# A change to a kernel

A Trainium2 kernel in raw Bass. Each change is traced through the code before it is run; then its result is given, and at the end why.

## The kernel

This version passes the check below. Parts that the changes do not touch are left out, as marked.

~~~python
from contextlib import ExitStack
import concourse.bass as bass
from concourse import mybir
F32 = mybir.dt.float32
F32R = mybir.dt.float32r
BF16 = mybir.dt.bfloat16
I32 = mybir.dt.int32
U32 = mybir.dt.uint32
ALU = mybir.AluOpType
ACT = mybir.ActivationFunctionType
AX_X = mybir.AxisListType.X
P = 128
# ... lines 13 to 17 left out
def wait_apart(engine, semaphore, value, passed):
    engine.wait_ge(semaphore, value)
    engine.sem_inc(passed, 1)
def reciprocal_sqrt(pool, out, variance, var_eps, scratch, step, count, done, passed):
    pool.tensor_scalar(var_eps, variance, EPS, None, ALU.add).then_inc(step, 1)
    wait_apart(pool, step, count + 1, passed)
    pool.tensor_scalar(out.bitcast(I32), var_eps.bitcast(I32), -0.5, RSQRT_MAGIC, ALU.mult, ALU.add).then_inc(step, 1)
    n = 2
    for i in range(NEWTON_STEPS):
        wait_apart(pool, step, count + n, passed)
        pool.tensor_tensor(scratch, var_eps, out, ALU.mult).then_inc(step, 1)
        wait_apart(pool, step, count + (n + 1), passed)
        pool.tensor_tensor(scratch, scratch, out, ALU.mult).then_inc(step, 1)
        wait_apart(pool, step, count + (n + 2), passed)
        pool.tensor_scalar(scratch, scratch, -0.5, 1.5, ALU.mult, ALU.add).then_inc(step, 1)
        wait_apart(pool, step, count + (n + 3), passed)
        last = pool.tensor_tensor(out, out, scratch, ALU.mult)
# ... lines 35 to 38 left out
def build_decoder(nc, x, ctx_t, wq_t, bq, wk_t, bk, wv_t, bv, wo_t, bo, slopes,
                  ssm_kernel, ssm_d, router_t, gate_up, down, out):
    B, T, E = x.shape
    H = slopes.shape[0]
    DH = E // H
    TT = T // P
    EC = E // P
    NT = B * TT
    HPC = P // DH
    Q_SCALE = DH ** -0.5
    SH = ssm_kernel.shape[0]
    SD = T // SH
    NE = router_t.shape[1]
    FI = down.shape[1]
# ... lines 53 to 55 left out
    with ExitStack() as whole:
        def sem(name):
            return whole.enter_context(nc.semaphore(name))
        def sbuf(name, shape, dt=F32, scope=whole):
            return scope.enter_context(nc.sbuf_tensor(name, shape, dt))
        def psum(name, shape, scope):
            return scope.enter_context(nc.psum_tensor(name, shape, F32))
        passed = sem("passed")
        ident = sbuf("ident", [P, P])
        all_stats = sbuf("all_stats", [P, NT, 6])
        all_moments = sbuf("all_moments", [P, NT, 2])
        all_rstd = sbuf("all_rstd", [P, NT])
        var_eps = sbuf("var_eps", [P, NT])
# ... lines 69 to 79 stand in the diff
        ctx_view = ctx_t.rearrange("(m p) n -> p m n", p=P)
        x1_rows = nc.dram_tensor("x1_rows", [B * T, E], F32)
        x1_tiles = x1_rows.rearrange("(n p) e -> p n e", p=P)
        kernel_pad = nc.dram_tensor("kernel_pad", [SH, P + E], F32)
        N_TOK = B * T
        TOP = 2
        N_TILES = TOP * N_TOK // P + NE
        TOKEN, BACK, SCORE, PAIR_ROW = 0, 1, 2, 4
        NO_ROW = 1.0e6
        TABLE_ROWS = NE * N_TOK + NE * P
        row_table = nc.dram_tensor("row_table", [TABLE_ROWS, PAIR_ROW], F32)
        xn_rows = nc.dram_tensor("xn_rows", [N_TOK, E], F32)
        with ExitStack() as scope:
            def sb(name, shape, dt=F32):
                return sbuf(name, shape, dt, scope)
            WEIGHT_BUFS = 2
# ... lines 96 to 106 stand in the diff
            moments = sb("moments", [P, TT, 2])
            rstd = sb("rstd", [P, TT])
            x_mid = [sb(f"x_mid{i}", [P, TT, E]) for i in range(2)]
            wo = [sb(f"wo_{part}", [P, EC, E], F32R) for part in ("hi", "lo")]
            bq_col = sb("bq_col", [P, EC])
            bk_col = sb("bk_col", [P, EC])
            bv_row = sb("bv_row", [P, E])
# ... lines 114 to 139 stand in the diff
            stack_load = [sem(f"stack_load{r}") for r in range(HPC)]
            w_load = [sem(f"w_in_load{i}") for i in range(WEIGHT_BUFS)]
            w_hi_ready = sem("w_hi_ready")
            w_ready = sem("w_ready")
            small_load = sem("small_load")
            kernel_store = sem("kernel_store")
            free_row_step = sem("free_row_step")
            free_rows_store = sem("free_rows_store")
            consts = sem("consts")
            alibi_step = sem("alibi_step")
# ... lines 150 to 159 left out
            q_done = sem("q_done")
            q_kept = sem("q_kept")
            k_done = sem("k_done")
# ... lines 163 to 170 stand in the diff
            x1_aggregated = sem("x1_aggregated")
            x1_moments = sem("x1_moments")
            x1_rstd_step = sem("x1_rstd_step")
            scores_ready = sem("scores_ready")
            max_ready = sem("max_ready")
            probs_ready = sem("probs_ready")
            probs_t_ready = sem("probs_t_ready")
            probs_t_kept = [sem(f"probs_t_kept{i}") for i in range(2)]
            pv_ready = sem("pv_ready")
            inv_ready = sem("inv_ready")
            o_kept = sem("o_kept")
            def after(k, par):
                return (k, 1) if par == 0 else (k + 1, 0)
            def before(k, par):
                return (k, 0) if par == 1 else (k - 1, 1)
            def batch(k, par):
                return k * 2 + par
# ... lines 188 to 196 stand in the diff
                emit(0, 0, False, True)
                with eng.Fori(0, B // 2 - 1) as k:
                    emit(k, 1, True, True)
                    emit(k + 1, 0, True, True)
                emit(B // 2 - 1, 1, True, False)
            block = scope.enter_context(nc.Block())
            @block.sync
            def _(sp):
# ... lines 205 to 210 left out
                def store_x1(k, par):
                    b = batch(k, par)
# ... lines 213 to 216 left out
                n = 0
                for src in (wq_t, wk_t, wv_t, wo_t):
# ... lines 219 to 226 stand in the diff
                sp.wait_ge(free_row_step, 2)
                sp.dma_start(row_table.rearrange("(p k) c -> p k c", p=P), free_rows[:]).then_inc(free_rows_store, 16)
                sp.wait_ge(kernel_ready, 3)
                sp.dma_start(kernel_pad[:, :], kernel_row[:]).then_inc(kernel_store, 16)
                with sp.Fori(2, B // 2) as k:
                    for par in range(2):
                        store_x1(k - 2, par)
                        load_x(k, par)
                for par in range(2):
                    store_x1(B // 2 - 2, par)
                sp.wait_ge(v_done, B * TT)
                sp.wait_ge(bias_added, B * TT)
                for r in range(HPC):
                    sp.wait_ge(stack_load[r], B * STACK_LOADS)
                for par in range(2):
                    sp.wait_ge(x1_stored[par], GB // 2 * 16)
                sp.wait_ge(free_rows_store, 16)
                sp.dma_start(ctx_g[:], ctx_view[:, :, 0:GB * T]).then_inc(ctx_load, 16)
# ... lines 245 to 247 left out
                for par in range(2):
                    sp.wait_ge(x1_stored[par], B // 2 * 16)
                sp.wait_ge(kernel_store, 16)
            @block.gpsimd
            def _(pool):
                pool.memset(ident[:], 0.0).then_inc(consts, 1)
# ... lines 254 to 256 left out
                pool.iota(dist_i[:], pattern=[[-1, T + P]], base=P, channel_multiplier=1).then_inc(consts, 1)
                pool.memset(kernel_row[:, 0:P], 0.0).then_inc(kernel_ready, 1)
                pool.memset(free_rows[:], 0.0).then_inc(free_row_step, 1)
                pool.wait_ge(free_row_step, 1)
                pool.memset(free_rows[:, :, BACK:BACK + 1], NO_ROW).then_inc(free_row_step, 1)
                def rstd_of(k, par):
                    wait_apart(pool, moments_ready, batch(k, par) * TT + TT, passed)
                    reciprocal_sqrt(pool, rstd[:], moments[:, :, 1], var_eps[:, 0:TT], newton[:, 0:TT], rstd_step,
                                    batch(k, par) * RSTD_OPS, rstd_ready, passed)
                def add_output_bias(k, par):
                    b = batch(k, par)
                    pool.wait_ge(small_load, 16 * 7)
                    wait_apart(pool, xn_ready, b * TT + TT, passed)
                    if not (isinstance(k, int) and k == 0):
                        wait_apart(pool, x1_stored[par], k * 16, passed)
                        wait_apart(pool, x1_stats, b * TT - TT, passed)
# ... lines 273 to 275 left out
                def stack(k, par, r, q_part):
                    b = batch(k, par)
                    wait_apart(pool, q_kept if q_part else k_kept, b * (2 * EC) + 2 * EC, passed)
                    if not is_first(k, par):
                        wait_apart(pool, scores_ready, head(k, par, r * EC) + EC - H, passed)
                    to, parts = (q_stack, (q_hi, q_lo, q_hi)) if q_part else (k_stack, (k_hi, k_hi, k_lo))
                    for n, part in enumerate(parts):
                        pool.dma_start(to[n * DH:n * DH + DH, r, :, :], part[r * DH:r * DH + DH, :, :])\
# ... lines 284 to 287 left out
                rstd_of(0, 1)
                add_output_bias(0, 0)
                for r in range(HPC):
                    for q_part in (True, False):
                        stack(0, 0, r, q_part)
                def step(k, par, has_before, has_after):
                    for i in range(H):
                        if has_before and has_after and i == 1:
                            rstd_of(*after(k, par))
                        if has_after and i == 7:
                            add_output_bias(*after(k, par))
                        if has_after and i in STACK_SLOTS:
                            stack(*after(k, par), *STACK_ORDER[STACK_SLOTS.index(i)])
                steps(pool, step)
                pool.wait_ge(x1_moments, GB)
                reciprocal_sqrt(pool, all_rstd[:, 0:GT], all_moments[:, 0:GT, 1], var_eps[:, 0:GT], newton[:, 0:GT],
                                x1_rstd_step, 0, x1_rstd, passed)
            @block.tensor
            def _(pe):
                def x_transposes(k, par, bank_read, read):
                    b = batch(k, par)
                    pe.wait_ge(xn_ready, b * TT + TT)
                    for half in range(2):
                        if bank_read is not None:
# ... lines 312 to 333 left out
                def token_rows(rows, w, tt, piece):
                    for e in (2 * piece, 2 * piece + 1):
                        for x_part, w_part in PARTS:
                            last = pe.matmul(ps_proj[:, tt, :], rows[x_part][:, e, tt * P:tt * P + P], w[w_part][:, e, :],
# ... lines 338 to 340 left out
                def v_rows(k, par, tt, piece):
                    if piece == 0:
                        pe.wait_ge(k_kept, batch(k, par) * (2 * EC) + (4 * tt + 4))
# ... lines 344 to 363 stand in the diff
                def scores(k, par, h):
                    b = batch(k, par)
# ... lines 366 to 368 left out
                    if not is_first(k, par, h):
# ... lines 370 to 374 left out
                def probs_transposes(k, par, h):
                    pe.wait_ge(probs_ready, head(k, par, h) + 1)
                    if not is_first(k, par, h):
                        pe.wait_ge(probs_t_kept[h % 2], batch(k, par) * (H // 2) + h // 2)
                    for jt in range(TT):
                        for tt in range(TT):
# ... lines 381 to 398 stand in the diff
                    for h in range(H):
                        if h + 2 < H:
# ... lines 401 to 408 stand in the diff
                        if has_after and h == O_SLOTS[-1]:
                            if has_before:
# ... lines 411 to 413 left out
                        if has_after:
                            for n in range(4):
                                if h == Q_SLOTS[n]:
                                    q_or_k(*nxt, n // 2, n % 2, wq, q_done)
                                if h == K_SLOTS[n]:
                                    q_or_k(*nxt, n // 2, n % 2, wk, k_done)
# ... lines 420 to 429 stand in the diff
                    pe.wait_ge(w_ready, halves)
                    for n in range(4):
                        q_or_k(0, 0, n // 2, n % 2, w, done)
                pe.wait_ge(w_ready, 6)
                for n in range(4):
                    v_rows(0, 0, n // 2, n % 2)
                pe.wait_ge(w_ready, 8)
# ... lines 437 to 444 stand in the diff
            def _(dve):
                def token_stats(k, par):
# ... lines 447 to 449 left out
                def token_moments(k, par):
                    wait_apart(dve, stats_ready, batch(k, par) * TT + TT, passed)
                    for tt in range(TT):
                        dve.bn_aggr(moments[:, tt, :], stats[:, tt, :]).then_inc(moments_ready, 1)
                def normalise(k, par, tt):
                    dve.wait_ge(rstd_ready, batch(k, par) + 1)
                    dve.tensor_scalar(xn[:, tt, :], x_in[par][:, tt, :], moments[:, tt, 0:1], rstd[:, tt:tt + 1],
                                      ALU.subtract, ALU.mult).then_inc(xn_ready, 1)
                def keep_t_lo(k, par, to, kept):
                    for half in range(2):
                        dve.wait_ge(kept, batch(k, par) * 4 + (2 * half + 1))
                        dve.tensor_tensor(to[1][:, 2 * half:2 * half + 2, :],
                                          ps_proj[:, half, :].rearrange("p (c t) -> p c t", t=T),
                                          to[0][:, 2 * half:2 * half + 2, :], ALU.subtract).then_inc(kept, 1)
                def keep_q_lo(k, par, half):
                    n = batch(k, par) * (2 * EC) + half * 4
                    for c in range(2):
                        f = 2 * half + c
                        dve.wait_ge(q_kept, n + (2 + c))
                        dve.scalar_tensor_tensor(q_lo[:, f, :], ps_proj[:, half, c * T:c * T + T], bq_col[:, f:f + 1],
                                                 q_hi[:, f, :], ALU.add, ALU.subtract).then_inc(q_kept, 1)
                def keep_k_lo(k, par, half):
                    n = batch(k, par) * (2 * EC) + half * 4
                    for c in range(2):
                        f = 2 * half + c
                        dve.wait_ge(k_kept, n + (2 + c))
                        dve.scalar_tensor_tensor(k_lo[:, f, :], ps_proj[:, half, c * T:c * T + T], bk_col[:, f:f + 1],
                                                 k_hi[:, f, :], ALU.add, ALU.subtract).then_inc(k_kept, 1)
                def keep_v(k, par, tt):
                    dve.wait_ge(v_done, batch(k, par) * TT + (tt + 1))
                    dve.tensor_tensor(v[par][:, tt, :], ps_proj[:, tt, :], bv_row[:], ALU.add).then_inc(v_kept, 1)
                def head_alibi(k, par, h):
                    if not is_first(k, par, h):
                        dve.wait_ge(max_ready, head(k, par, h) - 1)
                    dve.tensor_scalar(alibi[h % 2][:], dist_neg[:], slope_scaled[:, HEADS[h]:HEADS[h] + 1], None,
                                      ALU.mult).then_inc(alibi_ready, 1)
                def score_max(k, par, h):
                    g = head(k, par, h)
                    if not is_first(k, par, h):
                        dve.wait_ge(probs_ready, g - 1)
                    dve.wait_ge(alibi_ready, g + 1)
                    wait_apart(dve, scores_ready, g + 1, passed)
                    for tt in range(TT):
                        last = dve.tensor_tensor_reduce(neg_scores[h % 2][:, tt, :], ps_scores[h % 2][:, tt, :],
                                                        alibi[h % 2][:, P - P * tt:P - P * tt + T], -Q_SCALE, 3e38,
                                                        ALU.add, ALU.min, neg_max[par][:, h, tt:tt + 1])
                    last.then_inc(max_ready, 1)
# ... lines 497 to 515 stand in the diff
                    dve.wait_ge(bias_added, b * TT + TT)
                    dve.tensor_tensor(x_mid[par][:, tt, :], ps_proj[:, tt, :], x_mid[par][:, tt, :],
                                      ALU.add).then_inc(x1_ready, 1)
                def x1_statistics(k, par):
                    b = batch(k, par)
# ... lines 521 to 523 left out
                    wait_apart(dve, x1_stats, b * TT + TT, passed)
# ... lines 525 to 528 left out
                def step(k, par, has_before, has_after):
                    prev, nxt = before(k, par), after(k, par)
                    for h in range(H):
# ... lines 532 to 535 left out
                        if h + 1 < H:
                            score_max(k, par, h + 1)
                        elif has_after:
                            score_max(*nxt, 0)
                        if h + 2 < H:
                            head_alibi(k, par, h + 2)
# ... lines 542 to 550 stand in the diff
                            x1_statistics(*prev)
                        if has_after:
                            if h == 0 and has_before:
# ... lines 554 to 571 left out
                def split_lo(n):
                    w, half = halves[n]
                    dve.wait_ge(w_hi_ready, n + 1)
                    dve.tensor_tensor(w[1][:, 2 * half:2 * half + 2, :], w_in[n % WEIGHT_BUFS][:],
                                      w[0][:, 2 * half:2 * half + 2, :], ALU.subtract).then_inc(w_ready, 1)
# ... lines 577 to 585 left out
                dve.tensor_copy(dist[:], dist_i[:]).then_inc(alibi_step, 1)
                dve.wait_ge(alibi_step, 1)
                dve.tensor_scalar(dist_neg[:], dist[:], -1.0, None, ALU.mult).then_inc(alibi_step, 1)
                dve.wait_ge(alibi_step, 2)
                dve.tensor_tensor(dist_neg[:], dist_neg[:], dist[:], ALU.min).then_inc(alibi_step, 1)
                dve.tensor_scalar(slope_scaled[:], slope_row[:], 1 / Q_SCALE, None, ALU.mult).then_inc(alibi_step, 1)
# ... lines 592 to 601 left out
                split_lo(6)
                split_lo(7)
                dve.wait_ge(alibi_step, 4)
# ... lines 605 to 616 stand in the diff
            @block.scalar
            def _(act):
                def keep_t_hi(k, par, to, done, kept):
                    for half in range(2):
                        act.wait_ge(done, batch(k, par) * 2 + (half + 1))
                        if half:
                            act.wait_ge(kept, batch(k, par) * 4 + 2)
                        act.activation(to[0][:, 2 * half:2 * half + 2, :], ps_proj[:, half, :], ACT.Copy)\
                            .then_inc(kept, 1)
                def keep_q_hi(k, par, half):
                    act.wait_ge(q_done, batch(k, par) * 2 + (half + 1))
                    if half == 0 and not is_first(k, par):
                        for r in range(HPC):
                            act.wait_ge(stack_load[r], batch(k, par) * STACK_LOADS)
                    if half:
                        act.wait_ge(q_kept, batch(k, par) * (2 * EC) + 4)
# ... lines 633 to 636 left out
                def keep_k_hi(k, par, half):
                    act.wait_ge(k_done, batch(k, par) * 2 + (half + 1))
                    if half == 0 and not is_first(k, par):
                        for r in range(HPC):
                            act.wait_ge(stack_load[r], batch(k, par) * STACK_LOADS)
                    if half:
                        act.wait_ge(k_kept, batch(k, par) * (2 * EC) + 4)
                    for c in range(2):
                        f = 2 * half + c
                        act.activation(k_hi[:, f, :], ps_proj[:, half, c * T:c * T + T], ACT.Identity,
                                       bias=bk_col[:, f:f + 1]).then_inc(k_kept, 1)
                def exponentials(k, par, h):
                    g = head(k, par, h)
                    act.wait_ge(max_ready, g + 1)
                    if not is_first(k, par, h):
                        act.wait_ge(probs_t_ready, g - 1)
# ... lines 653 to 666 stand in the diff
                        if h == 0 and has_before and H - 1 not in VECTOR_HEADS:
# ... lines 668 to 679 stand in the diff
                            if has_after and h == Q_SLOTS[2 * half + 1]:
                                keep_q_hi(*nxt, half)
                            if has_after and h == K_SLOTS[2 * half + 1]:
                                keep_k_hi(*nxt, half)
                for dst, src in ((bq_col, bq), (bk_col, bk)):
                    act.dma_start(dst[:], src).then_inc(small_load, 16)
                for dst, src in ((bv_row, bv), (bo_row, bo), (slope_row, slopes)):
                    act.dma_start(dst[:], src.partition_broadcast(P)).then_inc(small_load, 16)
                act.dma_start(d_col[:], ssm_d.rearrange("(h o) -> h o", o=1)).then_inc(small_load, 16)
                act.dma_start(kernel_row[:, P:], ssm_kernel).then_inc(small_load, 16)
# ... lines 690 to 696 stand in the diff
                split_hi(1)
                keep_t_hi(0, 0, xn_t, xt_done, xt_kept)
                split_hi(2)
# ... lines 700 to 705 left out
                for half in range(2):
                    keep_k_hi(0, 0, half)
# ... lines 708 to 717 stand in the diff
        def pair_segments():
            segments = [(0, 0, 0, SD)]
            for d in range(1, SD // 2):
                segments += [(d * SD, 0, d, SD - d), (d * SD + SD - d, SD - d, 0, d)]
            return segments + [(SD // 2 * SD, 0, SD // 2, SD // 2)]
# ... lines 723 to 730 stand in the diff
            prods = [sb(f"prods{i}", [P, EC, GB, SD, SD]) for i in range(2)]
            xn_g = [sb(f"xn_g{i}", [P, TT, E]) for i in range(2)]
            ps_y = [psum(f"ps_y{i}", [P, EC, E], scope) for i in range(2)]
# ... lines 734 to 760 left out
            def _(sp):
                for g in range(2):
                    if g:
                        sp.wait_ge(pairs_ready, SH)
                        sp.dma_start(ctx_g[:], ctx_view[:, :, GB * T:]).then_inc(ctx_load, 16)
                    with sp.Fori(0, SH // TAP_BUFS) as k:
                        for r in range(TAP_BUFS):
                            sp.wait_ge(y_ready, k * TAP_BUFS + (g * SH + r + 1 - TAP_BUFS + Y_START))
# ... lines 769 to 771 left out
            def _(pool):
                def form_pairs(g, k, par):
                    pool.wait_ge(y_ready, k * 2 + (g * SH + par + 1 - 2 + Y_START))
# ... lines 775 to 779 left out
                def fold(g, k, par):
                    wait_apart(pool, prods_ready, k * 2 + (g * SH + par + 1 + PRODS_START), passed)
# ... lines 782 to 800 left out
            def _(pe):
# ... lines 802 to 812 left out
                def convolve(g, k, r):
# ... lines 814 to 816 left out
                    pe.wait_ge(tap_load[r], k * 16 + (g * (SH // TAP_BUFS) * 16 + 16))
# ... lines 818 to 824 left out
                for g in range(2):
# ... lines 826 to 830 left out
                    pe.wait_ge(c_xt_kept, (g + 1) * GB + XT_START)
# ... lines 832 to 834 left out
                    pe.wait_ge(z_ready, (g + 1) * SH + Z_START)
# ... lines 836 to 856 left out
            def _(dve):
# ... lines 858 to 862 left out
                def normalise(g, k, par):
                    n = k * 2 + (par + g * GB)
                    dve.wait_ge(c_xt_done, n + (1 - 2 + XT_DONE_START))
                    for tt in range(TT):
                        t = n * TT + tt
                        dve.tensor_scalar(xn_g[par][:, tt, :], row(x_res, t), all_moments[:, ds(t, 1), 0], all_rstd[:, ds(t, 1)],
                                          ALU.subtract, ALU.mult).then_inc(c_xn, 1)
# ... lines 870 to 885 left out
                def add_up(g, k, par):
                    wait_apart(dve, folded, k * 2 + (par + g * SH + 1), passed)
# ... lines 888 to 890 left out
                for g in range(2):
# ... lines 892 to 905 left out
                    dve.wait_ge(c_xt_kept, (g + 1) * GB + XT_START)
# ... lines 907 to 921 left out
        N_BATCHES = NT // BATCH
        ROUNDS = N_BATCHES // 2
# ... lines 924 to 930 stand in the diff
            def sb(name, shape, dt=F32):
# ... lines 932 to 938 stand in the diff
            def sb_in(part, name, shape, dt=F32):
                return sbuf(name, shape, dt, part)
            with ExitStack() as routing:
                xn_c = [sb_in(routing, f"xn_c{i}", [P, E]) for i in range(2 * BATCH)]
                w_half = [sb_in(routing, f"w_half{i}", [P, 2, 2 * FI]) for i in range(2)]
# ... lines 944 to 995 left out
            w_load = sem("w_load")
# ... lines 997 to 1073 left out
            def split_lo(eng, half, e):
                lo, hi = [w[:, ds(e, 1), 2 * half:2 * half + 2, :].rearrange("p o c f -> p (o c) f")
                          for w in (w_gu_lo, w_gu_hi)]
                eng.tensor_tensor(lo, w_half[half][:], hi, ALU.subtract).then_inc(w_gu_ready[half], 1)
# ... lines 1078 to 1081 left out
            def _(sp):
                sp.dma_start(w_router[:], router_t.rearrange("(c p) n -> p c n", p=P)).then_inc(router_load, 16)
                for e in range(NE):
# ... lines 1085 to 1089 left out
                    sp.dma_start(w_down[:, e, :, :], down[e].rearrange("(c p) n -> p c n", p=P)).then_inc(w_load, 16)
# ... lines 1091 to 1100 left out
                def load_pairs(kk, r, last):
                    n = tile_no(kk, r)
                    if not first_round(kk):
                        wait_apart(sp, y_ready, n + 1 - RING + Y_START, passed)
                        wait_apart(sp, pair_load[r], kk * 16, passed)
                    first = sp.value_load(tile_row_i[0:1, ds(n, 1)], min_val=0, max_val=TABLE_ROWS - P)
                    sp.dma_start(pair_row[r][:], row_table[ds(first, P), :]).then_inc(pair_load[r], 16)
# ... lines 1108 to 1111 left out
            def _(pool):
# ... lines 1113 to 1131 left out
                def scatter_pairs(k, par, last):
                    wait_apart(pool, pair_rows_ready, batch_no(k, par) + 1, passed)
# ... lines 1134 to 1139 left out
                def route_step(k, par, last):
                    if not (first_round(k) and par == 0):
                        e = batch_no(*batch_before(k, par))
                        wait_apart(pool, w_gu_hi_ready, e * 2 + 2, passed)
# ... lines 1144 to 1148 left out
                def gather(kk, r):
                    n = tile_no(kk, r)
                    wait_apart(pool, take_ready, n + 1, passed)
                    if not (first_round(kk) and r < BUFS):
                        wait_apart(pool, st_done, n + 1 - BUFS, passed)
# ... lines 1154 to 1157 left out
                def tile_step(kk, r, last):
                    if exists(last, r, AHEAD):
                        gather(*at(kk, r, AHEAD))
                    wait_apart(pool, y_ready, tile_no(kk, r) + 1 + Y_START, passed)
                    if not (first_round(kk) and r == 0):
                        wait_apart(pool, y_scattered[(r - 1) % BUFS], turn(kk, r - 1) * 16 + 16, passed)
# ... lines 1164 to 1174 left out
            def _(pe):
# ... lines 1176 to 1264 left out
                pe.wait_ge(w_load, 16 * NE)
# ... lines 1266 to 1273 left out
            def _(act):
                act.sem_inc(nt_kept, NT_START)
                act.sem_inc(y_ready, Y_START)
                def split_hi(e):
                    act.wait_ge(x2_stored, e * 16 + 16)
                    for half in range(2):
                        act.wait_ge(w_half_load[half], e * 16 + 16)
                        act.activation(w_gu_hi[:, ds(e, 1), 2 * half:2 * half + 2, :].rearrange("p o c f -> p (o c) f"),
                                       w_half[half][:], ACT.Copy).then_inc(w_gu_hi_ready, 1)
# ... lines 1283 to 1285 left out
                def route_step(k, par, last):
                    for i in range(BATCH):
# ... lines 1288 to 1292 left out
                        act.dma_start(xn_view[:, ds(t, 1), :], xn_c[buf][:].unsqueeze(1)).then_inc(n_stored[buf], 16)
# ... lines 1294 to 1483 left out
def kernel(x, ctx_2048, L0_attn_Wq, L0_attn_bq, L0_attn_Wk, L0_attn_bk, L0_attn_Wv, L0_attn_bv,
# ... lines 1485 to 1489 left out
    B, T, E = x.shape
# ... lines 1491 to 1514 left out
~~~

## The check

Each version is built for the chip and then run in the instruction-level simulator with its race detector on. The run must end, and the outputs must be finite and agree with the reference within bounds. A version can fail by a data race, a semaphore race, a deadlock, NaN or inf, wrong values, a read of memory that it has not written, or a refusal by the build. The simulator fills memory that was never written with NaN and refuses most reads of bytes that still belong to an earlier tile. The race detector takes semaphore waits and drains, with what follows from them, as order. Queue order serves between TensorE's matmuls and transposes, except in the row-tile case below; on another engine it does not order a compute instruction's write after an earlier compute instruction's read, whatever the distance. It also counts as data races, when nothing orders them, two engines on one PSUM bank and 32-partition quadrant, reads included; two matmuls from different row tiles of one tiling mode into one bank and quadrant; and two Pool instructions in which different Q7 cores both read or both write the same 16 partitions, the cores being counted from each operand's start partition. A wait on an engine's compute instruction covers its earlier compute instructions. Most reads of SBUF or PSUM bytes last written under another tensor's name are refused, padding included.

## Change 1, to the kernel above

~~~diff
--- before.py
+++ after.py
@@ -69,11 +69,13 @@
         newton = sbuf("newton", [P, NT])
         GB = B // 2
         GT = GB * TT
+        FC = FI // P
         with ExitStack() as last_of_all:
+            w_down = sbuf("w_down", [P, NE, FC, E], scope=last_of_all)
             w_gu_hi = sbuf("w_gu_hi", [P, NE, EC, 2 * FI], F32R, scope=last_of_all)
         with ExitStack() as later:
+            ctx_g = sbuf("ctx_g", [P, EC, GB * T], scope=later)
             x_res = sbuf("x_res", [P, NT, E], scope=later)
-            ctx_g = sbuf("ctx_g", [P, EC, GB * T], scope=later)
         x1_load = [sem(f"x1_load{g}") for g in range(2)]
         ctx_load = sem("ctx_load")
         x1_rstd = sem("x1_rstd")
@@ -96,11 +98,9 @@
             wq, wk, wv = [[sb(f"{name}_{part}", [P, EC, E], F32R) for part in ("hi", "lo")]
                           for name in ("wq", "wk", "wv")]
             xn_t = [sb(f"xn_t_{part}", [P, EC, T], F32R) for part in ("hi", "lo")]
-            w_in = [sb(f"w_in{i}", [P, 2, E]) for i in range(WEIGHT_BUFS)]
             q_hi, q_lo, k_hi, k_lo = [sb(name, [P, EC, T], F32R) for name in ("q_hi", "q_lo", "k_hi", "k_lo")]
             x_in = [sb(f"x_in{i}", [P, TT, E]) for i in range(2)]
             xn = sb("xn", [P, TT, E])
-            free_rows = sb("free_rows", [P, TABLE_ROWS // P, PAIR_ROW])
             x1_stats_of = sb("x1_stats_of", [P, TT, 6])
             x1_moments_of = sb("x1_moments_of", [P, TT, 2])
             stats = sb("stats", [P, TT, 6])
@@ -114,26 +114,30 @@
             bo_row = sb("bo_row", [P, E])
             slope_row = sb("slope_row", [P, H])
             slope_scaled = sb("slope_scaled", [P, H])
-            dist_i = sb("dist_i", [P, T + P], I32)
-            dist = sb("dist", [P, T + P])
             dist_neg = sb("dist_neg", [P, T + P])
             alibi = [sb(f"alibi{i}", [P, T + P]) for i in range(2)]
-            kernel_row = sb("kernel_row", [SH, P + E])
             d_col = sb("d_col", [SH, 1])
             q_stack = sb("q_stack", [3 * DH, HPC, EC, T], F32R)
             k_stack = sb("k_stack", [3 * DH, HPC, EC, T], F32R)
             v = [sb(f"v{i}", [P, TT, E]) for i in range(2)]
             neg_scores = [sb(f"neg_scores{i}", [P, TT, T]) for i in range(2)]
             probs = [sb(f"probs{i}", [P, TT, T]) for i in range(2)]
-            probs_t = [sb(f"probs_t{i}", [P, TT, T]) for i in range(2)]
+            with ExitStack() as at_start:
+                w_in = [sbuf(f"w_in{i}", [P, 2, E], scope=at_start) for i in range(WEIGHT_BUFS)]
+                free_rows = sbuf("free_rows", [P, TABLE_ROWS // P, PAIR_ROW], scope=at_start)
+                dist_i = sbuf("dist_i", [P, T + P], I32, scope=at_start)
+                dist = sbuf("dist", [P, T + P], scope=at_start)
+            kernel_row = sb("kernel_row", [SH, P + E])
+            probs_t = [sb(f"probs_t{i}", [P, TT, T]) for i in range(2 * HPC)]
+            inv_b = sb("inv_b", [P, HPC, T])
             neg_max = [sb(f"neg_max{i}", [P, H, TT]) for i in range(2)]
             row_sum = [sb(f"row_sum{i}", [P, TT, H]) for i in range(2)]
             inv_sum = sb("inv_sum", [P, TT, H])
-            o_norm = sb("o_norm", [P, TT, E])
+            o_norm = sb("o_norm", [P, HPC, T])
             o_t = [sb(f"o_t_{part}", [P, EC, T], F32R) for part in ("hi", "lo")]
             ps_scores = [psum(f"ps_scores{i}", [P, TT, T], scope) for i in range(2)]
             ps_probs_t = [psum(f"ps_probs_t{i}", [P, TT, T], scope) for i in range(2)]
-            ps_o = psum("ps_o", [P, TT, E], scope)
+            ps_o = psum("ps_o", [P, HPC, T], scope)
             ps_proj = psum("ps_proj", [P, 2, E], scope)
             x_load = [sem(f"x_load{i}") for i in range(2)]
             x1_stored = [sem(f"x1_stored{i}") for i in range(2)]
@@ -163,8 +167,10 @@
             k_kept = sem("k_kept")
             v_done = sem("v_done")
             v_kept = sem("v_kept")
-            ot_done = sem("ot_done")
-            ot_kept = sem("ot_kept")
+            inv_spread = sem("inv_spread")
+            inv_kept = sem("inv_kept")
+            o_hi_kept = sem("o_hi_kept")
+            o_lo_kept = sem("o_lo_kept")
             wo_done = sem("wo_done")
             x1_ready = sem("x1_ready")
             x1_stats = sem("x1_stats")
@@ -188,9 +194,12 @@
             def head(k, par, h):
                 return k * (2 * H) + (par * H + h)
             HEADS = [c * HPC + r for r in range(HPC) for c in range(EC)]
-            O_SLOTS, Q_SLOTS, K_SLOTS, V_SLOTS = (2, 2, 3, 4), (5, 6, 6, 7), (8, 8, 9, 10), (11, 12, 13, 14)
+            INV_SLOT, NORM_SLOT = 1, 2
+            O_SLOTS, Q_SLOTS, K_SLOTS, V_SLOTS = (4, 5, 5, 6), (7, 8, 8, 9), (9, 10, 10, 11), (12, 13, 14, 15)
             VECTOR_HEADS = (1, 5, 9, 13)
             STACK_LOADS = 6 * 16
+            def quad(k, par, r):
+                return batch(k, par) * HPC + r
             def is_first(k, par, h=0):
                 return isinstance(k, int) and k == 0 and par == 0 and h < 2
             def steps(eng, emit):
@@ -219,8 +228,15 @@
                     for half in range(2):
                         if n >= WEIGHT_BUFS:
                             sp.wait_ge(w_ready, n + 1 - WEIGHT_BUFS)
-                        sp.dma_start(w_in[n % WEIGHT_BUFS][:],
-                                     src.rearrange("(h c p) f -> h p c f", h=2, p=P)[half]).then_inc(w_load[n % WEIGHT_BUFS], 16)
+                        if src is wo_t:
+                            by_quad = src.rearrange("(c r d) f -> c d r f", c=EC, r=HPC)
+                            for c in range(EC):
+                                sp.dma_start(w_in[n % WEIGHT_BUFS][c * DH:c * DH + DH, :, :],
+                                             by_quad[c][:, 2 * half:2 * half + 2, :]).then_inc(w_load[n % WEIGHT_BUFS], 16)
+                        else:
+                            sp.dma_start(w_in[n % WEIGHT_BUFS][:],
+                                         src.rearrange("(h c p) f -> h p c f", h=2, p=P)[half])\
+                                .then_inc(w_load[n % WEIGHT_BUFS], 16)
                         n += 1
                 load_x(1, 0)
                 load_x(1, 1)
@@ -344,20 +360,21 @@
                     last = token_rows(xn_t, wv, tt, piece)
                     if piece == 1:
                         last.then_inc(v_done, 1)
-                def o_transposes(k, par, v_read):
-                    pe.wait_ge(o_kept, batch(k, par) * TT + TT)
+                def spread_inverses(k, par, v_read):
+                    pe.wait_ge(inv_ready, batch(k, par) + 1)
                     for half in range(2):
                         if v_read is not None:
                             pe.wait_ge(v_kept, v_read + half)
                         for c in range(2):
+                            r = 2 * half + c
                             for tt in range(TT):
-                                e = 2 * half + c
-                                last = pe.transpose(ps_proj[:, half, c * T + tt * P:c * T + tt * P + P],
-                                                    o_norm[:, tt, e * P:e * P + P], ident[:])
-                        last.then_inc(ot_done, 1)
+                                last = pe.matmul(ps_proj[:, half, c * T + tt * P:c * T + tt * P + P],
+                                                 inv_sum[:, tt, r * EC:r * EC + EC].unsqueeze(2).to_broadcast([P, EC, DH]),
+                                                 ident[:], start=True, stop=True, is_transpose=True)
+                        last.then_inc(inv_spread, 1)
                 def output_rows(k, par, tt, piece):
                     if piece == 0:
-                        pe.wait_ge(ot_kept, batch(k, par) * 4 + 4)
+                        pe.wait_ge(o_lo_kept, batch(k, par) * 2 + 2)
                     last = token_rows(o_t, wo, tt, piece)
                     if piece == 1:
                         last.then_inc(wo_done, 1)
@@ -381,18 +398,20 @@
                             last = pe.transpose(ps_probs_t[h % 2][:, jt, tt * P:tt * P + P],
                                                 probs[h % 2][:, tt, jt * P:jt * P + P], ident[:])
                     last.then_inc(probs_t_ready, 1)
-                def pv(k, par, h):
+                def pv(k, par, r):
                     b = batch(k, par)
-                    if h == 0:
+                    if r == 0:
                         pe.wait_ge(v_kept, b * TT + TT)
-                        if not is_first(k, par):
-                            pe.wait_ge(o_kept, b * TT)
-                    pe.wait_ge(probs_t_kept[h % 2], b * (H // 2) + (h // 2 + 1))
-                    features = slice(HEADS[h] * DH, HEADS[h] * DH + DH)
-                    for tt in range(TT):
-                        for jt in range(TT):
-                            last = pe.matmul(ps_o[:, tt, features], probs_t[h % 2][:, jt, tt * P:tt * P + P],
-                                             v[par][:, jt, features], start=(jt == 0), stop=(jt == TT - 1))
+                    if r % 2 == 0 and not is_first(k, par):
+                        pe.wait_ge(o_kept, b * 2 - 1 + r // 2)
+                    for parity in range(2):
+                        pe.wait_ge(probs_t_kept[parity], b * (H // 2) + (r + 1) * (HPC // 2))
+                    for jt in range(TT):
+                        for c in range(EC):
+                            h = r * EC + c
+                            features = slice(HEADS[h] * DH, HEADS[h] * DH + DH)
+                            last = pe.matmul(ps_o[c * DH:c * DH + DH, r, :], v[par][:, jt, features],
+                                             probs_t[h % (2 * HPC)][:, jt, :], start=(jt == 0), stop=(jt == TT - 1))
                     last.then_inc(pv_ready, 1)
                 def step(k, par, has_before, has_after):
                     b, prev, nxt = batch(k, par), before(k, par), after(k, par)
@@ -401,8 +420,8 @@
                             scores(k, par, h + 2)
                         elif has_after:
                             scores(*nxt, h + 2 - H)
-                        if has_before and h == 1:
-                            o_transposes(*prev, b * TT + 1)
+                        if has_before and h == INV_SLOT:
+                            spread_inverses(*prev, b * TT + 1)
                         for n, slot in enumerate(O_SLOTS):
                             if has_before and h == slot:
                                 output_rows(*prev, n // 2, n % 2)
@@ -420,10 +439,10 @@
                                 if h == V_SLOTS[n]:
                                     v_rows(*nxt, n // 2, n % 2)
                         probs_transposes(k, par, h)
-                        if h:
-                            pv(k, par, h - 1)
-                        elif has_before:
-                            pv(*prev, H - 1)
+                        if h and h % EC == 0:
+                            pv(k, par, h // EC - 1)
+                        elif h == 0 and has_before:
+                            pv(*prev, HPC - 1)
                 pe.wait_ge(consts, 2)
                 x_transposes(0, 0, None, 0)
                 for w, done, halves in ((wq, q_done, 2), (wk, k_done, 4)):
@@ -437,8 +456,8 @@
                 scores(0, 0, 0)
                 scores(0, 0, 1)
                 steps(pe, step)
-                pv(B // 2 - 1, 1, H - 1)
-                o_transposes(B // 2 - 1, 1, None)
+                pv(B // 2 - 1, 1, HPC - 1)
+                spread_inverses(B // 2 - 1, 1, None)
                 for n in range(4):
                     output_rows(B // 2 - 1, 1, n // 2, n % 2)
             @block.vector
@@ -497,19 +516,25 @@
                 def keep_probs_t(k, par, h):
                     g = head(k, par, h)
                     dve.wait_ge(probs_t_ready, g + 1)
-                    if not is_first(k, par, h):
-                        dve.wait_ge(pv_ready, g - 1)
-                    dve.tensor_copy(probs_t[h % 2][:], ps_probs_t[h % 2][:]).then_inc(probs_t_kept[h % 2], 1)
-                def keep_o(k, par):
+                    if not (is_first(k, par) and h < 2 * EC):
+                        dve.wait_ge(pv_ready, quad(k, par, h // EC) - 1)
+                    dve.tensor_copy(probs_t[h % (2 * HPC)][:], ps_probs_t[h % 2][:]).then_inc(probs_t_kept[h % 2], 1)
+                def invert_sums(k, par):
                     b = batch(k, par)
-                    dve.wait_ge(pv_ready, b * H + H)
+                    dve.wait_ge(probs_ready, b * H + H)
                     dve.reciprocal(inv_sum[:], row_sum[par][:]).then_inc(inv_ready, 1)
-                    dve.wait_ge(inv_ready, b + 1)
-                    for tt in range(TT):
-                        dve.tensor_tensor(o_norm[:, tt, :].rearrange("p (h d) -> p h d", d=DH),
-                                          ps_o[:, tt, :].rearrange("p (h d) -> p h d", d=DH),
-                                          inv_sum[:, tt, :].unsqueeze(2).to_broadcast([P, H, DH]),
-                                          ALU.mult).then_inc(o_kept, 1)
+                def normalise_o(k, par):
+                    b = batch(k, par)
+                    for half in range(2):
+                        dve.wait_ge(pv_ready, b * HPC + 2 * half + 2)
+                        dve.wait_ge(inv_kept, b * 2 + (half + 1))
+                        dve.tensor_tensor(o_norm[:, 2 * half:2 * half + 2, :], ps_o[:, 2 * half:2 * half + 2, :],
+                                          inv_b[:, 2 * half:2 * half + 2, :], ALU.mult).then_inc(o_kept, 1)
+                def keep_o_lo(k, par):
+                    for half in range(2):
+                        dve.wait_ge(o_hi_kept, batch(k, par) * 2 + (half + 1))
+                        dve.tensor_tensor(o_t[1][:, 2 * half:2 * half + 2, :], o_norm[:, 2 * half:2 * half + 2, :],
+                                          o_t[0][:, 2 * half:2 * half + 2, :], ALU.subtract).then_inc(o_lo_kept, 1)
                 def add_attention(k, par, tt):
                     b = batch(k, par)
                     dve.wait_ge(wo_done, b * TT + (tt + 1))
@@ -542,9 +567,11 @@
                         elif has_after:
                             head_alibi(*nxt, h + 2 - H)
                         if has_before and h == 0:
-                            keep_o(*prev)
-                        if has_before and h == 1:
-                            keep_t_lo(*prev, o_t, ot_kept)
+                            invert_sums(*prev)
+                        if has_before and h == NORM_SLOT:
+                            normalise_o(*prev)
+                        if has_before and h == NORM_SLOT + 1:
+                            keep_o_lo(*prev)
                         if has_before and h in (O_SLOTS[1], O_SLOTS[3]):
                             add_attention(*prev, O_SLOTS.index(h) // 2)
                         if has_before and h == O_SLOTS[3] + 1:
@@ -605,12 +632,14 @@
                 head_alibi(0, 0, 0)
                 head_alibi(0, 0, 1)
                 score_max(0, 0, 0)
+                dve.wait_ge(free_rows_store, 16)
                 steps(dve, step)
                 last = (B // 2 - 1, 1)
                 if H - 1 in VECTOR_HEADS:
                     keep_probs_t(*last, H - 1)
-                keep_o(*last)
-                keep_t_lo(*last, o_t, ot_kept)
+                invert_sums(*last)
+                normalise_o(*last)
+                keep_o_lo(*last)
                 for tt in range(TT):
                     add_attention(*last, tt)
                 x1_statistics(*last)
@@ -653,14 +682,24 @@
                     for tt in range(TT):
                         last = act.activation(probs[h % 2][:, tt, :], neg_scores[h % 2][:, tt, :], ACT.Exp,
                                               bias=neg_max[par][:, h, tt:tt + 1], scale=-1.0,
-                                              accum_out=row_sum[par][:, tt, HEADS[h]:HEADS[h] + 1])
+                                              accum_out=row_sum[par][:, tt, h:h + 1])
                     last.then_inc(probs_ready, 1)
                 def keep_probs_t(k, par, h):
                     g = head(k, par, h)
                     act.wait_ge(probs_t_ready, g + 1)
-                    if not is_first(k, par, h):
-                        act.wait_ge(pv_ready, g - 1)
-                    act.activation(probs_t[h % 2][:], ps_probs_t[h % 2][:], ACT.Copy).then_inc(probs_t_kept[h % 2], 1)
+                    if not (is_first(k, par) and h < 2 * EC):
+                        act.wait_ge(pv_ready, quad(k, par, h // EC) - 1)
+                    act.activation(probs_t[h % (2 * HPC)][:], ps_probs_t[h % 2][:], ACT.Copy).then_inc(probs_t_kept[h % 2], 1)
+                def keep_inverses(k, par):
+                    for half in range(2):
+                        act.wait_ge(inv_spread, batch(k, par) * 2 + (half + 1))
+                        act.activation(inv_b[:, 2 * half:2 * half + 2, :], ps_proj[:, half, :], ACT.Copy)\
+                            .then_inc(inv_kept, 1)
+                def keep_o_hi(k, par):
+                    for half in range(2):
+                        act.wait_ge(o_kept, batch(k, par) * 2 + (half + 1))
+                        act.activation(o_t[0][:, 2 * half:2 * half + 2, :], o_norm[:, 2 * half:2 * half + 2, :], ACT.Copy)\
+                            .then_inc(o_hi_kept, 1)
                 def step(k, par, has_before, has_after):
                     prev, nxt = before(k, par), after(k, par)
                     for h in range(H):
@@ -668,12 +707,14 @@
                             keep_probs_t(*prev, H - 1)
                         if h and h - 1 not in VECTOR_HEADS:
                             keep_probs_t(k, par, h - 1)
-                        if has_before and h == 1:
-                            keep_t_hi(*prev, o_t, ot_done, ot_kept)
                         if h + 1 < H:
                             exponentials(k, par, h + 1)
                         elif has_after:
                             exponentials(*nxt, 0)
+                        if has_before and h == INV_SLOT:
+                            keep_inverses(*prev)
+                        if has_before and h == NORM_SLOT:
+                            keep_o_hi(*prev)
                         if has_after and h == O_SLOTS[-1]:
                             keep_t_hi(*nxt, xn_t, xt_done, xt_kept)
                         for half in range(2):
@@ -690,7 +731,7 @@
                 halves = [(w, half) for w in (wq, wk, wv, wo) for half in range(2)]
                 def split_hi(n):
                     w, half = halves[n]
-                    act.wait_ge(w_load[n % WEIGHT_BUFS], n // WEIGHT_BUFS * 16 + 16)
+                    act.wait_ge(w_load[n % WEIGHT_BUFS], n // WEIGHT_BUFS * 16 + (EC * 16 if w is wo else 16))
                     act.activation(w[0][:, 2 * half:2 * half + 2, :], w_in[n % WEIGHT_BUFS][:], ACT.Copy)\
                         .then_inc(w_hi_ready, 1)
                 split_hi(0)
@@ -708,10 +749,14 @@
                 split_hi(6)
                 split_hi(7)
                 exponentials(0, 0, 0)
+                act.wait_ge(w_ready, 8)
+                act.wait_ge(free_rows_store, 16)
+                act.wait_ge(alibi_step, 4)
                 steps(act, step)
                 if H - 1 not in VECTOR_HEADS:
                     keep_probs_t(B // 2 - 1, 1, H - 1)
-                keep_t_hi(B // 2 - 1, 1, o_t, ot_done, ot_kept)
+                keep_inverses(B // 2 - 1, 1)
+                keep_o_hi(B // 2 - 1, 1)
         PAIRS = SD * (SD + 1) // 2
         TAP_BUFS = 4
         FOLD = 2
@@ -723,8 +768,8 @@
         with ExitStack() as scope:
             def sb(name, shape, dt=F32):
                 return sbuf(name, shape, dt, scope)
+            sbuf("ctx_g_place", [P, EC, GB * T])
             sbuf("x_res_place", [P, NT, E])
-            sb("ctx_g_place", [P, EC, GB * T])
             q_g = sb("q_g", [P, EC, GB * T])
             taps = [sb(f"taps{i}", [P, E]) for i in range(TAP_BUFS)]
             pairs = [sb(f"pairs{i}", [P, EC, GB, PAIRS]) for i in range(2)]
@@ -924,7 +969,6 @@
         RING = 8
         BUFS = 4
         AHEAD = 3
-        FC = FI // P
         ROUTE_OPS = 24
         assert NE == 8 and N_TILES % RING == 0 and N_BATCHES % 2 == 0 and ROUNDS >= 2 and RING == 2 * BUFS
         with ExitStack() as scope:
@@ -932,7 +976,6 @@
                 return sbuf(name, shape, dt, scope)
             w_gu_lo = sb("w_gu_lo", [P, NE, EC, 2 * FI], F32R)
             w_gu = (w_gu_hi, w_gu_lo)
-            w_down = sb("w_down", [P, NE, FC, E])
             w_router = sb("w_router", [P, EC, NE])
             tile_expert_i = sb("tile_expert_i", [P, N_TILES], I32)
             tile_row_i = sb("tile_row_i", [P, N_TILES], I32)
~~~

### Trace

1. The diff, hunk by hunk.
 - Early scopes: `FC` moves up; `w_down` enters `last_of_all` ahead of `w_gu_hi`; `ctx_g` goes ahead of `x_res`.
 - Attention buffers: `w_in`, `free_rows`, `dist_i`, `dist` move into an inner scope `at_start`. `kernel_row` moves behind it. `probs_t` becomes 8 buffers, `inv_b` is new, and `o_norm` and `ps_o` become `[P, HPC, T]`.
 - Semaphores: `ot_*` go; `inv_spread`, `inv_kept`, `o_hi_kept`, `o_lo_kept` come. Slots move and `quad` is new.
 - SP: the `wo_t` loads become four DMAs per half.
 - PE: `spread_inverses` replaces `o_transposes`; `pv` runs per quad of heads, into column tiles.
 - DVE: `invert_sums`, `normalise_o`, `keep_o_lo`, and a wait on `free_rows_store`.
 - ACT: `row_sum` indexed by `h`, `keep_inverses`, `keep_o_hi`, a new `w_load` count, three waits before `steps`.
 - Later phases: `ctx_g_place` first and in `whole`; the late `w_down` and `FC` lines go.

2. Sizes. `3 * DH` partitions, 16 heads (`O_SLOTS` up to 15) and bank-sized `ps_proj` rows fit DH = 32, EC = 4, HPC = 4, E = 512, T = 256, TT = 2. `ctx_g` and `w_down` both sit at the base, and `x_res` and `w_gu_hi` both follow. Does `ctx_g` loaded inside the attention block hit live bytes? It now lies over the first projection weights. The load follows `sp.wait_ge(v_done, B * TT)`, and PE runs q and k of each batch before its v, so those weights are dead. The lines that load `x_res` are left out, so its overlap is not judged.

3. `w_down` takes the bytes of `ctx_g`. Its writer is the DMA in the last phase, `sp.dma_start(w_down[:, e, :, :], ...)`, and PE waits `pe.wait_ge(w_load, 16 * NE)`. The bytes are written under that name before use.

4. The `at_start` region. The `with ExitStack() as at_start:` block allocates `w_in0` first (`[P, 2, E]` F32, 4096 bytes per partition), then `w_in1`, `free_rows` (its size depends on B), `dist_i` and `dist` (1536 each). The block then ends, which gives the space back while the names live on. That is the same device that lets `last_of_all` and `later` share their base with the attention buffers.
 The next line is `kernel_row = sb("kernel_row", [SH, P + E])`: 640 F32, 2560 bytes. It is allocated at the first free byte, which is the first byte of `w_in0`. So `kernel_row` bytes 0 to 2559 on partitions 0 to SH-1 are `w_in0` bytes 0 to 2559. Before the change both stood in `scope` and were disjoint.

5. Is anything ordering the two? `kernel_row` is written at the start: Pool `pool.memset(kernel_row[:, 0:P], 0.0).then_inc(kernel_ready, 1)`, behind a memset and an iota with no printed wait, and ACT `act.dma_start(kernel_row[:, P:], ssm_kernel)`, among ACT's opening DMAs. `w_in0` is written by SP for n = 0, the first half of `wq_t`: the guard `if n >= WEIGHT_BUFS` is false for 0 and 1, so no wait comes first. Three queues touch the same bytes and no semaphore links SP's first load to the memset or to ACT's load. Lines 254-256 of Pool are left out, but ACT's printed DMA alone has the same conflict, and the Trainium skill's DMA page says that DMAs are ordered only by a wait on a completion semaphore.

6. Does a later wait rescue it? The loads for n = 2, 4, 6 write `w_in0` again after `sp.wait_ge(w_ready, n + 1 - WEIGHT_BUFS)`, on a semaphore that the weight splits raise. SP's `sp.wait_ge(kernel_ready, 3)` comes after all weight loads and precedes only the read `kernel_pad[:, :] <- kernel_row`. It does not put the first writes in an order. The store would also find bytes last written as `w_in0`, and ACT's `split_hi(0)` may read bytes last written as `kernel_row`; those are later consequences. Finding: two unordered writes to the same SBUF bytes at the very start.

7. The added waits `act.wait_ge(free_rows_store, 16)`, `w_ready` 8 and `alibi_step` 4 protect the other overlay: `probs_t` and `inv_b` over `w_in`, `free_rows`, `dist`. DVE waits for `free_rows_store` too, and its own `alibi_step` 4 comes before. These cover `probs_t`, not `kernel_row`.

8. `wo` load count. n = 6 on buffer 0: earlier loads 3 × 16 = 48, then 4 × 16 gives 112; `6 // 2 * 16 + 64` = 112. n = 7 agrees. Row `c*128 + r*32 + d` lands on partition `c*32 + d`, chunk r, which is the layout of `o_t`.

9. `pv`. Outputs are 32 partitions at `c * DH`, K = 128, 256 columns, half a bank. Do interleaved `start` matmuls clear each other's bits? For jt = 0 and 1 the four c lie in different quadrants, and the Trainium skill's PSUM page clears bits per bank and quadrant. r = 1 starts after r = 0 has finished in that bank, and data stays. Closed.

10. `pv` waits. b = 1, r = 0: `o_kept` ≥ 1, batch 0's half 0; r = 2: ≥ 2. `probs_t_kept` for r = 0, b = 0: 2 per parity, heads 0 to 3. `probs_t` head 8 reuses buffer 0 and waits `pv_ready` ≥ 1, the quad that read it. Parity 1 is raised by both DVE and ACT, but transposes of h wait for h-2 to be kept, so the increments have one order.

11. `spread_inverses`. inv_sum column `r*4 + c` is repeated 32 times, so output partition `c*32 + d` holds head c of quad r, agreeing with `accum_out` at `h`. Identity is fp32 and so is the output. Whether the builder takes a stationary operand of three dimensions with a zero step is not shown.

12. Waits in a middle step. DVE h = 0 inverts; PE h = 1 spreads; ACT h = 1 keeps; DVE h = 2 multiplies after `pv_ready` from PE h = 0; ACT h = 2 rounds; DVE h = 3 subtracts; PE h = 4 uses it. No cycle among these. `o_norm` is rewritten by DVE after its own read in `keep_o_lo`; `wo_done` waited in `add_attention` follows `o_lo_kept`, which closes that. At the end `spread_inverses(..., None)` relies on `inv_ready`, after DVE's last read of `ps_proj`.

13. At h = 9 the first K piece is issued before the last Q piece, in different banks; the wait inside `q_or_k` is left out, so this stays open.

14. Ranking. The shared bytes of `kernel_row` and `w_in0` are touched by the first instructions of SP, Pool and ACT, on every schedule, with no ordering. The conflicting writes come before any read of these bytes, so the race should be met before a refused read or a wrong value. Steps 11 and 13 are only possible. The forecast is a data race.

Verdict before the run: it fails with a data race (chance of passing: 6 in 100).

### Result

The version was refused by the build.

~~~text
AssertionError: matmul: the stationary operand (lhsT) lowers to [[32, 128], [1, 4], [0, 32]], which must be a [K, M] pattern with exactly one free dimension (got 3 dims including the partition dim); slice or rearrange lhsT so its free dims merge (the compiler back end: "RHS AP can only have one free dimension")
  line 458, in _: steps(pe, step)
  line 208, in steps: emit(k, 1, True, True)
  line 424, in step: spread_inverses(*prev, b * TT + 1)
  line 371, in spread_inverses: last = pe.matmul(ps_proj[:, half, c * T + tt * P:c * T + tt * P + P],
~~~

## Trying a fix

The message says that the stationary operand of the `matmul` in `spread_inverses` lowers to `[[32, 128], [1, 4], [0, 32]]`. The slice of `inv_sum` gives step 1, count EC = 4; `.unsqueeze(2).to_broadcast([P, EC, DH])` adds step 0, count 32. These two dimensions cannot merge, yet only one free dimension is allowed. Change 1 added that operand. A repair can supply 128 contiguous columns per quad. `invert_sums` can write the repeats itself, since a Vector input may be a broadcast; four narrow column tiles would need more instructions. Separately, step 4's overlay stands behind this refusal: `kernel_row` follows the closed `at_start` scope and shares bytes with `w_in0`, whose first writes are unordered with its own. It can be allocated ahead of that scope.

~~~diff
--- before.py
+++ after.py
@@ -123,4 +123,5 @@
             neg_scores = [sb(f"neg_scores{i}", [P, TT, T]) for i in range(2)]
             probs = [sb(f"probs{i}", [P, TT, T]) for i in range(2)]
+            kernel_row = sb("kernel_row", [SH, P + E])
             with ExitStack() as at_start:
                 w_in = [sbuf(f"w_in{i}", [P, 2, E], scope=at_start) for i in range(WEIGHT_BUFS)]
@@ -128,10 +129,9 @@
                 dist_i = sbuf("dist_i", [P, T + P], I32, scope=at_start)
                 dist = sbuf("dist", [P, T + P], scope=at_start)
-            kernel_row = sb("kernel_row", [SH, P + E])
             probs_t = [sb(f"probs_t{i}", [P, TT, T]) for i in range(2 * HPC)]
             inv_b = sb("inv_b", [P, HPC, T])
             neg_max = [sb(f"neg_max{i}", [P, H, TT]) for i in range(2)]
             row_sum = [sb(f"row_sum{i}", [P, TT, H]) for i in range(2)]
-            inv_sum = sb("inv_sum", [P, TT, H])
+            inv_sum = sb("inv_sum", [P, TT, E])
             o_norm = sb("o_norm", [P, HPC, T])
             o_t = [sb(f"o_t_{part}", [P, EC, T], F32R) for part in ("hi", "lo")]
@@ -369,7 +369,6 @@
                             r = 2 * half + c
                             for tt in range(TT):
-                                last = pe.matmul(ps_proj[:, half, c * T + tt * P:c * T + tt * P + P],
-                                                 inv_sum[:, tt, r * EC:r * EC + EC].unsqueeze(2).to_broadcast([P, EC, DH]),
-                                                 ident[:], start=True, stop=True, is_transpose=True)
+                                last = pe.transpose(ps_proj[:, half, c * T + tt * P:c * T + tt * P + P],
+                                                    inv_sum[:, tt, r * P:r * P + P], ident[:])
                         last.then_inc(inv_spread, 1)
                 def output_rows(k, par, tt, piece):
@@ -523,5 +522,6 @@
                     b = batch(k, par)
                     dve.wait_ge(probs_ready, b * H + H)
-                    dve.reciprocal(inv_sum[:], row_sum[par][:]).then_inc(inv_ready, 1)
+                    dve.reciprocal(inv_sum[:].rearrange("p t (h d) -> p t h d", d=DH),
+                                   row_sum[par][:].unsqueeze(3).to_broadcast([P, TT, H, DH])).then_inc(inv_ready, 1)
                 def normalise_o(k, par):
                     b = batch(k, par)
~~~

The transpose now reads 128 adjacent columns, as the removed `o_transposes` did, and column `r * P + c * DH + d` holds head `r * EC + c`. `kernel_row` no longer shares bytes with `w_in0`, and `probs_t` alone covers the start buffers. The wider `inv_sum` takes 3968 more bytes per partition; the printed buffers, with B likely 16, then total about 206 of 208 KiB. That space total and left-out waits are the main risks, but a pass is more likely. Chance of passing: 77 in 100.

The patched version deadlocked.

~~~text
DeadlockException: Deadlock detected!
simulate(): machine quiescent with 17 timeline(s) still parked — deadlock:
  Core 0: SP waits for DVE, DVE waits for SP.
  The program has branches, so an instruction said to be still to come may never run.
  Core 0: SP is stuck at I-78 (EventSemaphore, just before kernel.py:219): xn_ready (Sem129) is 2 and must be >= 4. DVE I-2469 (TensorScalarPtr, kernel.py:474) would add 1, but comes 22 instructions after I-2444, where DVE is stuck; 5 more instructions would add to it.
  Core 0: DVE is stuck at I-2444 (EventSemaphore, just before kernel.py:511): free_rows_store (Sem120) is 0 and must be >= 16. SP I-81 (DMACopy, kernel.py:244) would add 16, but comes 2 instructions after I-78, where SP is stuck.
  Core 0: ACT is stuck at I-3440 (EventSemaphore, just before kernel.py:683): free_rows_store (Sem120) is 0 and must be >= 16. SP I-81 (DMACopy, kernel.py:
~~~

### A second try, on top of the first

The first fault is gone: the kernel builds and runs, and a deadlock that the refusal hid now shows. SP is stuck just before `kernel.py:219`, where `xn_ready` is 2 and must be >= 4: likely the wait inside `load_x(1, 1)`, for batch 1 to be normalised. The store of `free_rows`, the only one to raise `free_rows_store`, stands behind that call. DVE would next raise `xn_ready` at I-2469, but is stuck 22 instructions earlier on `dve.wait_ge(free_rows_store, 16)`, added by change 1 ahead of `steps`. ACT waits for the same store. The order after the store is needed, since `probs_t` overlies `free_rows`. The repair has to issue the store before either `load_x` call; it needs only Pool's two early memsets, `free_row_step` 2.

~~~diff
--- before.py
+++ after.py
@@ -239,8 +239,8 @@
                                 .then_inc(w_load[n % WEIGHT_BUFS], 16)
                         n += 1
+                sp.wait_ge(free_row_step, 2)
+                sp.dma_start(row_table.rearrange("(p k) c -> p k c", p=P), free_rows[:]).then_inc(free_rows_store, 16)
                 load_x(1, 0)
                 load_x(1, 1)
-                sp.wait_ge(free_row_step, 2)
-                sp.dma_start(row_table.rearrange("(p k) c -> p k c", p=P), free_rows[:]).then_inc(free_rows_store, 16)
                 sp.wait_ge(kernel_ready, 3)
                 sp.dma_start(kernel_pad[:, :], kernel_row[:]).then_inc(kernel_store, 16)
~~~

SP now issues the store after the weight loads and a wait on early Pool memsets, neither of which needs the steps of DVE or ACT, so both added waits can be met and `xn_ready` can then reach 4. `load_x` keeps its own waits and its order. Nothing new touches `free_rows`. The remaining risk is a race or a wrong value in the quad scheme, which has not yet run, or a wait in a left-out line. Chance of passing: 77 in 100.

The patched version passed the check.

The run confirms that the patched version builds, ends and agrees with the reference; it was not run on a chip. The patch cures the fault for the check and keeps the quad scheme. It gives up 3968 bytes per partition and the early place of both `load_x` calls ahead of the store. No run tested the `kernel_row` hunk alone. The content of `load_x` and B = 16 were guesses at left-out lines, marked likely; the run shows only that the new order suffices. The second try said that the store has to come before either `load_x` call, which is stricter than the report: `xn_ready` had already reached 2 and SP was stuck on the count of 4, so, if that is the wait of `load_x(1, 1)`, a place between the two calls would also break the cycle. That place was not run.

## Why change 1 failed

The rule comes from the first message: the stationary operand must be a [K, M] pattern whose free dimensions are one or merge into one. Before the change `o_transposes` met it with the plain slice `o_norm[:, tt, e * P:e * P + P]`. `emit(0, 0, False, True)` skips `spread_inverses`, so only the next step stops the build.

The second fault has its own rule: an engine that waits for an increment must not itself stand ahead of work which the issuer of that increment waits for first. Before the change DVE and ACT did not wait for `free_rows_store` ahead of their steps. SP could therefore wait in its queue while DVE went on, and the place of the store behind both `load_x` calls did no harm.

On a chip. The build refuses this version, so no program exists and nothing reaches a chip.

The trace in hindsight. Step 11 reached the right operand and went no further: "Whether the builder takes a stationary operand of three dimensions with a zero step is not shown." It never wrote the pattern out.

Step 14 then ranked this only as possible, below a race that is met in simulation, though a build check comes before any run.

Step 7 took the added waits on `free_rows_store` as protection and did not ask where SP issues the store. Step 12 looked for a cycle only in a middle step, so the one at the start was missed.

The race of steps 4 to 6 is well founded in the printed lines but was not run. The patched version does not have it, because it allocates `kernel_row` before `at_start`.

Step 2 also names the wrong tuple: the slot 15 stands in `V_SLOTS`, while `O_SLOTS` ends at 6. The 16 heads do not depend on it. Step 2 sized no overlap: `ctx_g` takes 4096 × `GB` bytes per partition from the first byte of `wq`, and the value of `B` is not printed. That it ends within the projection weights was assumed.

Step 7 was also wrong to put `inv_b` over the start buffers, though nothing rests on it. In the failing version `inv_b` begins 2560 + 8 × 2048 = 18944 bytes into that region, and the start buffers take 11392 + 256 × `B` bytes. They would reach it only from `B` = 30, where `ctx_g_place`, `x_res_place` and `q_g` alone, 8192 × `B` bytes, exceed the 224 KiB of a partition.

To carry over. When a change hands `pe.matmul` a sliced, rearranged or broadcast view as its stationary operand, write out its step and count pairs and check that the free dimensions merge into one. Do this before ranking faults that need a run to appear. When a change adds a wait, find the instruction that raises the semaphore and check that nothing ahead of it in its queue waits, directly or through another engine, for work that stands behind the new wait.
